# A change to a kernel

A Trainium2 kernel in raw Bass for eight cores. Each change is traced through the code before it is run; then its result is given, and at the end why.

## The inputs

From the reference program:

~~~python
kernel_name = 'mk_prb_d1_jaxref_1024_09bb2d'
def setup_inputs(seed: int = 0):
    np.random.seed(seed)
    _w = jnp.asarray
    def _L0_attn_setup():
        import jax, jax.numpy as jnp
        from jax import lax
        import numpy as np
        import math
        EMBED_DIM = 1024
        NUM_HEADS = 16
        REDUCTION = 2
        key = jax.random.key(seed)
        ks = jax.random.split(key, 11)
        B, N, C = (2, 4096, EMBED_DIM)
        s = 1.0 / math.sqrt(C)
        return {'x': jax.random.normal(ks[0], (B, N, C), jnp.float32), 'q_w': jax.random.normal(ks[1], (C, C), jnp.float32) * s, 'q_b': jax.random.normal(ks[2], (C,), jnp.float32) * s, 'k_w': jax.random.normal(ks[3], (C, C), jnp.float32) * s, 'k_b': jax.random.normal(ks[4], (C,), jnp.float32) * s, 'v_w': jax.random.normal(ks[5], (C, C), jnp.float32) * s, 'v_b': jax.random.normal(ks[6], (C,), jnp.float32) * s, 'conv_w': jax.random.normal(ks[7], (C, 1, 3), jnp.float32) * 0.5, 'conv_b': jax.random.normal(ks[8], (C,), jnp.float32) * 0.1, 'out_w': jax.random.normal(ks[9], (C, C), jnp.float32) * s, 'out_b': jax.random.normal(ks[10], (C,), jnp.float32) * s}
    _L0_attn_in = _L0_attn_setup()
    def _L0_ffn_setup():
        import jax, jax.numpy as jnp
        import numpy as np
        H = 1024
        I = 4096
        E = 4
        LN_EPS = 1e-12
        def _layer_norm(x, gamma, beta, eps=LN_EPS):
            mu = jnp.mean(x, axis=-1, keepdims=True)
            var = jnp.mean(jnp.square(x - mu), axis=-1, keepdims=True)
            return (x - mu) * jax.lax.rsqrt(var + eps) * gamma + beta
        key = jax.random.key(seed)
        ks = jax.random.split(key, 8)
        B, S = (4, 512)
        scale = 0.02
        return {'hidden_states': jax.random.normal(ks[0], (B, S, H), jnp.float32), 'W_router': jax.random.normal(ks[1], (H, E), jnp.float32) * scale, 'W1': jax.random.normal(ks[2], (E, H, I), jnp.float32) * scale, 'b1': jax.random.normal(ks[3], (E, I), jnp.float32) * scale, 'Wo': jax.random.normal(ks[4], (I, H), jnp.float32) * scale, 'bo': jax.random.normal(ks[5], (H,), jnp.float32) * scale, 'ln_gamma': jnp.ones((H,), jnp.float32), 'ln_beta': jnp.zeros((H,), jnp.float32)}
    _L0_ffn_in = _L0_ffn_setup()
    _d = {
        "L0_attn_x": _L0_attn_in["x"],
        "L0_attn_q_w": _L0_attn_in["q_w"],
        "L0_attn_q_b": _L0_attn_in["q_b"],
        "L0_attn_k_w": _L0_attn_in["k_w"],
        "L0_attn_k_b": _L0_attn_in["k_b"],
        "L0_attn_v_w": _L0_attn_in["v_w"],
        "L0_attn_v_b": _L0_attn_in["v_b"],
        "L0_attn_conv_w": _L0_attn_in["conv_w"],
        "L0_attn_conv_b": _L0_attn_in["conv_b"],
        "L0_attn_out_w": _L0_attn_in["out_w"],
        "L0_attn_out_b": _L0_attn_in["out_b"],
        "L0_ffn_W_router": _L0_ffn_in["W_router"],
        "L0_ffn_W1": _L0_ffn_in["W1"],
        "L0_ffn_b1": _L0_ffn_in["b1"],
        "L0_ffn_Wo": _L0_ffn_in["Wo"],
        "L0_ffn_bo": _L0_ffn_in["bo"],
        "L0_ffn_ln_gamma": _L0_ffn_in["ln_gamma"],
        "L0_ffn_ln_beta": _L0_ffn_in["ln_beta"],
    }
    _x0 = _d["L0_attn_x"]
    _d["L0_attn_x"] = jax.random.normal(jax.random.fold_in(jax.random.key(seed), 1), (16, 2048, 1024), dtype=_x0.dtype)
    del _x0
    return _d
~~~

## The kernel

This version passes the check below. Parts that the changes do not touch are left out, as marked.

~~~python
import numpy as np
import contextlib
import concourse.bass as bass
import concourse.mybir as mybir
from concourse.bass_utils import run_bass_kernel_spmd
F32 = mybir.dt.float32
BF16 = mybir.dt.bfloat16
I32 = mybir.dt.int32
U8 = mybir.dt.uint8
AF = mybir.ActivationFunctionType
ALU = mybir.AluOpType
AX = mybir.AxisListType
N_CORES = 8
D = 1024
CC = 8
NE = 4
NIS = 8
NH = 16
HP = NH // 2
LN1_EPS = 1e-5
LN2_EPS = 1e-12
ENGS = ("sync", "scalar", "vector", "tensor", "gpsimd")
class Sem:
    def __init__(self, handle, name):
        self.h = handle
        self.name = name
        self.n = 0
class Emitter:
    def __init__(self):
        self.ops = {e: [] for e in ENGS}
    def emit(self, eng, fn, waits=(), incs=()):
        ws = tuple((s, v) for (s, v) in waits if v and v > 0)
        for s, k in incs:
            s.n += k
        self.ops[eng].append((fn, ws, tuple(incs)))
    def run(self, eng_name, eng):
        for fn, waits, incs in self.ops[eng_name]:
            for s, v in waits:
                eng.wait_ge(s.h, v)
            instr = fn(eng) if fn is not None else None
            for s, k in incs:
                instr.then_inc(s.h, k)
def pack_inputs(inputs):
    f = np.ascontiguousarray
    d = {}
    def packT(w):
        return f(w.T.reshape(CC, 128, D).transpose(1, 0, 2).reshape(128, CC * D))
    d["qwT"] = packT(np.asarray(inputs["L0_attn_q_w"], np.float32))
    d["kwT"] = packT(np.asarray(inputs["L0_attn_k_w"], np.float32))
    d["vwT"] = packT(np.asarray(inputs["L0_attn_v_w"], np.float32))
    d["owT"] = packT(np.asarray(inputs["L0_attn_out_w"], np.float32))
    d["qb"] = f(np.asarray(inputs["L0_attn_q_b"], np.float32).reshape(CC, 128).T)
    d["kb"] = f(np.asarray(inputs["L0_attn_k_b"], np.float32).reshape(CC, 128).T)
    cw = np.asarray(inputs["L0_attn_conv_w"], np.float32).reshape(D, 3)
    d["convw"] = f(cw.reshape(CC, 128, 3).transpose(1, 0, 2).reshape(128, CC * 3))
    d["convb"] = f(np.asarray(inputs["L0_attn_conv_b"], np.float32).reshape(CC, 128).T)
    wr = np.asarray(inputs["L0_ffn_W_router"], np.float32)
    d["wr"] = f(wr.T)
    w1 = np.asarray(inputs["L0_ffn_W1"], np.float32)
    d["w1"] = f(w1.reshape(NE, CC, 128, NIS, 512).transpose(0, 3, 2, 1, 4)
                .reshape(NE * NIS, 128, 4, 1024).transpose(0, 2, 1, 3))
    b1 = np.asarray(inputs["L0_ffn_b1"], np.float32)
    d["b1"] = f(b1.reshape(NE, 32, 128).transpose(0, 2, 1).reshape(NE * 128, 32))
    wo = np.asarray(inputs["L0_ffn_Wo"], np.float32)
    d["wo"] = f(wo.reshape(NIS, 4, 128, D))
    d["rows"] = f(np.stack([
        np.asarray(inputs["L0_ffn_ln_gamma"], np.float32),
        np.asarray(inputs["L0_ffn_ln_beta"], np.float32),
        np.asarray(inputs["L0_attn_out_b"], np.float32),
        np.asarray(inputs["L0_ffn_bo"], np.float32),
        np.asarray(inputs["L0_attn_v_b"], np.float32),
    ], axis=0))
    d["eye"] = np.eye(128, dtype=np.float32)
    d["tri"] = f(np.triu(np.ones((128, 128), np.float32), 1))
    return d
class Tok:
    def __init__(self):
        self.bank = {i: [] for i in range(8)}
        self.store = []
        self.xload = []
        self.rc = []
def build_nc(seq=2048, nb=2, debug=False):
    NT = seq // 128
    KEYS = seq // 2
    NKC = KEYS // 128
    NQB = seq // 512
    NTOK = nb * seq
    TILE = 256
    NF = NTOK // TILE
    NHF = NE - 1
    NJ = NF + NHF
    NSL = 2 * NF + NHF
    UNITS = []
    for u in range(NF):
        UNITS.append(u)
        if u % (NF // NHF) == NF // NHF - 1 and u < NF - 1 and len(UNITS) - u - 1 < NHF - 1:
            UNITS.append(NF + len(UNITS) - u - 1)
    UNITS.append(NJ - 1)
    NW1SLOT = 6
    NPAIR = NQB * HP
    nc = bass.Bass("TRN2", target_bir_lowering=False)
    def din(name, shape, dt=F32):
        return nc.dram_tensor(name, shape, dt, kind="ExternalInput").ap()
    def dint(name, shape, dt):
        return nc.dram_tensor(name, shape, dt, kind="Internal").ap()
    x_d = din("x", [NTOK, D])
    out_d = nc.dram_tensor("out", [NTOK, D], F32, kind="ExternalOutput").ap()
    qwT_d, kwT_d, vwT_d, owT_d = [din(n, [128, CC * D]) for n in ("qwT", "kwT", "vwT", "owT")]
    qb_d, kb_d = din("qb", [128, CC]), din("kb", [128, CC])
    convw_d, convb_d = din("convw", [128, CC * 3]), din("convb", [128, CC])
    wr_d = din("wr", [NE, D])
    w1_d = din("w1", [NE * NIS, 4, 128, 1024])
    b1_d = din("b1", [NE * 128, 32])
    wo_d = din("wo", [NIS, 4, 128, 1024])
    rows_d = din("rows", [5, D])
    tri_d, eye_d = din("tri", [128, 128]), din("eye", [128, 128])
    scrWo = dint("scrWo", [NIS * 128, 4 * D], BF16)
    scrW1 = dint("scrW1", [NE * NIS * 128, CC * 512], BF16)
    xn_d = dint("xn_d", [NTOK + 128, D], F32)
    xa_d = dint("xa_d", [NTOK + 128, D], F32)
    st = contextlib.ExitStack()
    def sb(name, shape, dt):
        return st.enter_context(nc.sbuf_tensor(name, shape, dt))
    def mksem(name):
        return Sem(st.enter_context(nc.semaphore(name)), name)
    sCONST, sCAST, sCASTO, sROW, sRT, sRT2 = [mksem(n) for n in ("sCONST", "sCAST", "sCASTO", "sROW", "sRT", "sRT2")]
    sWQ, sWK, sWV, sWO, sWR, sVB = [mksem(n) for n in ("sWQ", "sWK", "sWV", "sWO", "sWR", "sVB")]
    sX = [mksem(f"sX{i}") for i in range(4)]
    sXN = [mksem(f"sXN{i}") for i in range(4)]
    sSTL = [mksem(f"sSTL{i}") for i in range(3)]
    sSTS = [mksem(f"sSTS{i}") for i in range(3)]
    sW1 = [mksem(f"sW1_{i}") for i in range(6)]
    sWo = [mksem(f"sWo{i}") for i in range(NIS)]
    sB1 = [mksem(f"sB1_{i}") for i in range(2)]
    sXG = [mksem(f"sXG{i}") for i in range(3)]
    sXA = [mksem(f"sXA{i}") for i in range(2)]
    sYO = [mksem(f"sYO{i}") for i in range(2)]
    sT, sSC, sV, sG = mksem("sT"), mksem("sSC"), mksem("sV"), mksem("sG")
    own = {"tensor": sT, "scalar": sSC, "vector": sV, "gpsimd": sG}
    E = Emitter()
    K = Tok()
    def op(eng, fn, waits=(), inc=True):
        E.emit(eng, fn, waits=list(waits), incs=[(own[eng], 1)] if inc else [])
        return (own[eng], own[eng].n)
    def dma(eng, fn, sem, waits=()):
        E.emit(eng, fn, waits=list(waits), incs=[(sem, 16)])
        return (sem, sem.n)
    eye_bf = sb("eye_bf", [128, 128], BF16)
    ones64 = sb("ones64", [128, 64], BF16)
    qb_sb = sb("qb_sb", [128, CC], F32)
    kb_sb = sb("kb_sb", [128, CC], F32)
    convw_sb = sb("convw_sb", [128, CC * 3], F32)
    convb_sb = sb("convb_sb", [128, CC], F32)
    texp = sb("texp", [1, NJ], I32)
    perm = sb("perm", [128, NSL], I32)
    masks_all = sb("masks_all", [128, nb * NT * NE], F32)
    lg = sb("lg", [128, NT * NE], F32)
    mtmp = sb("mtmp", [128, NT], F32)
    lst = sb("lst", [128, 4, 12], F32)
    lmv = sb("lmv", [128, 4, 2], F32)
    lrs = sb("lrs", [128, 4, 4], F32)
    mhalf = sb("mhalf", [128, 2], F32)
    b1t = sb("b1t", [128, 2, 32], F32)
    mv = sb("mv", [128, 2, 2], F32)
    bst = sb("bst", [128, 2, 12], F32)
    rsd = sb("rsd", [128, 4], F32)
    def place(name, shape, dt, off):
        with contextlib.ExitStack() as c:
            if off:
                c.enter_context(nc.sbuf_tensor("pad_" + name, [128, off], U8))
            return c.enter_context(nc.sbuf_tensor(name, shape, dt))
    def bank(name, shape, dt, at):
        with contextlib.ExitStack() as c:
            if at:
                c.enter_context(nc.psum_tensor("pad_" + name, [128, at * 512], F32))
            return c.enter_context(nc.psum_tensor(name, shape, dt))
    KB = 1024
    O_QT, O_KT, O_V, O_OW, O_QW, O_VW, O_KW, O_ROWS = [k * KB for k in (0, 32, 48, 64, 80, 96, 112, 128)]
    O_XNT = 144 * KB
    O_XNB = O_XNT + 2 * 8320
    O_P = O_XNB + 4 * KB
    O_OTP = O_P + 8 * KB
    O_RC = O_OTP + 16 * KB
    O_STG = O_RC + 2 * KB
    qT = place("qT", [128, NQB, HP, 512], BF16, O_QT)
    kT = place("kT", [128, HP, KEYS], BF16, O_KT)
    v_sb = place("v_sb", [128, NKC, D], BF16, O_V)
    ow = place("ow", [128, CC * D], BF16, O_OW)
    qw = place("qw", [128, CC * D], BF16, O_QW)
    vw = place("vw", [128, CC * D], BF16, O_VW)
    kw = place("kw", [128, CC * D], BF16, O_KW)
    wrb = place("wrb", [128, NE, D], F32, O_XNT)
    row = [place(f"row{i}", [128, D], F32, O_ROWS + i * 4 * KB) for i in range(4)]
    xnT = [place(f"xnT{i}", [128, CC, 520], BF16, O_XNT + i * 8320) for i in range(2)]
    dump = place("dump", [128, D], F32, O_XNB)
    xnb = [place(f"xnb{i}", [128, D], BF16, O_XNB + i * 2 * KB) for i in range(2)]
    vb_bc = place("vb_bc", [128, D], F32, O_P)
    ctmp = [place(f"ctmp{i}", [128, 256], F32, O_P + 4 * KB + i * KB) for i in range(4)]
    pbuf = [place(f"pbuf{i}", [128, 1024], BF16, O_P + i * 2 * KB) for i in range(4)]
    xd = [place(f"xd{i}", [128, CC, 256], BF16, O_OTP + i * 4 * KB) for i in range(2)]
    otp = [place(f"otp{i}", [128, HP, 512], BF16, O_OTP + i * 8 * KB) for i in range(2)]
    rc = place("rc", [128, 512], F32, O_RC)
    stg = [place(f"stg{i}", [128, D], F32, O_STG + i * 4 * KB) for i in range(3)]
    ps_s = [bank(f"ps_s{i}", [128, 1024], F32, 2 * i) for i in range(2)]
    ps_q = [bank(f"ps_q{i}", [128, 512], F32, i) for i in range(4)]
    ps_a = [bank(f"ps_a{i}", [128, 512], F32, 4 + 2 * i) for i in range(2)]
    ps_m = [bank(f"ps_m{i}", [128, 512], F32, 5 + 2 * i) for i in range(2)]
    ps_t = {i: bank(f"ps_t{i}", [128, CC, 128], BF16, i) for i in (5, 7)}
    m_const = None
    for dst, src in [(eye_bf, eye_d), (qb_sb, qb_d), (kb_sb, kb_d), (convw_sb, convw_d), (convb_sb, convb_d)]:
        m_const = dma("gpsimd", lambda g, d_=dst, s_=src: g.dma_start(d_[:, :], s_[:, :]), sCONST)
    op("vector", lambda v: v.memset(mhalf[:, :], -0.5))
    op("vector", lambda v: v.memset(lg[:, :], 0.0))
    m_ones = op("vector", lambda v: v.memset(ones64[:, :], 1.0))
    def load_w(dst, src, sem, waits=()):
        return dma("gpsimd", lambda g: g.dma_start(dst[:, :], src[:, :]), sem, waits)
    W = {}
    ring = {"n": 0, "free": [[], [], [], []], "xnb": [[], []]}
    tile_in = {}
    xn_at, xnt_at = {}, {}
    q_last, kv_last, conv_last = {}, {}, {}
    def a_load(gt):
        s_ = ring["n"] % 4
        ring["n"] += 1
        m = dma("sync", lambda s, s_=s_: s.dma_start(row[s_][:, :], x_d[gt * 128:(gt + 1) * 128, :]),
                sX[s_], ring["free"][s_])
        tile_in[gt] = [s_, m]
    def a_stats(gt):
        s_, m = tile_in[gt]
        for h in range(2):
            m2 = op("vector", lambda v, h_=h: v.bn_stats(
                lst[:, s_, 6 * h_:6 * h_ + 6], row[s_][:, h_ * 512:(h_ + 1) * 512]), [m])
        m = op("vector", lambda v: v.bn_aggr(lmv[:, s_, :], lst[:, s_, :]), [m2])
        m = op("vector", lambda v: v.tensor_scalar(
            lrs[:, s_, 0:1], lmv[:, s_, 1:2], LN1_EPS, None, op0=ALU.add), [m])
        m = op("gpsimd", lambda g: g.tensor_tensor(
            lrs[:, s_, 1:2], lrs[:, s_, 0:1], mhalf[:, 0:1], op=ALU.pow), [m])
        m = op("gpsimd", lambda g: g.tensor_scalar(
            lrs[:, s_, 2:3], lmv[:, s_, 0:1], lrs[:, s_, 1:2], -1.0, op0=ALU.mult, op1=ALU.mult), [m])
        tile_in[gt].append(m)
    def a_norm(gt):
        s_, _, m = tile_in[gt]
        x2 = gt % 2
        m2 = op("scalar", lambda s: s.activation(
            xnb[x2][:, :], row[s_][:, :], AF.Identity, bias=lrs[:, s_, 2:3], scale=lrs[:, s_, 1:2]),
            [m] + ring["xnb"][x2] + ([K.router] if gt >= NT else []))
        m1 = op("gpsimd", lambda g: g.tensor_scalar(
            row[s_][:, :], row[s_][:, :], lrs[:, s_, 1:2], lrs[:, s_, 2:3], op0=ALU.mult, op1=ALU.add), [m2])
        xn_at[gt] = dma("sync", lambda s: s.dma_start(xn_d[gt * 128:(gt + 1) * 128, :], row[s_][:, :]),
                        sXN[s_], [m1])
        ring["free"][s_] = [xn_at[gt]]
        tile_in[gt].append(m2)
    def a_transpose(gt, at):
        b, t = divmod(gt, NT)
        blk, q = t // 4, t % 4
        x2, dst = gt % 2, xnT[(t // 4) % 2]
        gb = b * NQB + blk
        m2 = tile_in[gt][3]
        for cc in range(CC):
            m = op("tensor", lambda t_, c=cc: t_.transpose(
                ps_t[at][:, c, :], xnb[x2][:, c * 128:(c + 1) * 128], eye_bf[:, :]),
                ([m2, m_const] + K.bank[at]) if cc == 0 else [], inc=cc == CC - 1)
        ring["xnb"][x2] = [m]
        w = [m]
        if gb >= 2:
            w.append(q_last[gb - 2])
        if b:
            w.append(K.router)
        me = op("vector", lambda v: v.tensor_copy(dst[:, :, 8 + q * 128:8 + (q + 1) * 128], ps_t[at][:, :, :]), w)
        K.bank[at] = [me]
        if q == 3:
            xnt_at[gb] = me
# ... lines 273 to 275 left out
    def acc_bank():
        r = qr[0] % 4
        qr[0] += 1
        return r
    xd_free = [[], []]
    conv_m = {}
    tap = [[], []]
    def conv(b, blk, cc):
        x = xnT[blk % 2]
        i = cc % 2
        gb = b * NQB + blk
        w = [xnt_at[gb], m_const]
        if cc == 0:
            if blk == 0:
                conv_m["edge", gb] = op("vector", lambda v: v.memset(x[:, :, 7:8], 0.0), w)
            else:
                conv_m["edge", gb] = op("vector", lambda v: v.tensor_copy(
                    x[:, :, 7:8], xnT[(blk - 1) % 2][:, :, 519:520]), w)
            w = w + xd_free[blk % 2] + ([pv_last[b - 1]] if b else [])
        w.append(conv_m["edge", gb])
        m = op("scalar", lambda s: s.activation(
            ctmp[2 * i][:, :], x[:, cc, 7:518:2], AF.Identity, bias=convb_sb[:, cc:cc + 1],
            scale=convw_sb[:, 3 * cc:3 * cc + 1]), w + tap[i])
        m = op("vector", lambda v: v.scalar_tensor_tensor(
            ctmp[2 * i + 1][:, :], x[:, cc, 8:519:2], convw_sb[:, 3 * cc + 1:3 * cc + 2], ctmp[2 * i][:, :],
            op0=ALU.mult, op1=ALU.add), [m])
        tap[i] = [m]
        conv_m[gb] = op("vector", lambda v: v.scalar_tensor_tensor(
            xd[blk % 2][:, cc, :], x[:, cc, 9:520:2], convw_sb[:, 3 * cc + 2:3 * cc + 3], ctmp[2 * i + 1][:, :],
            op0=ALU.mult, op1=ALU.add), [m])
    def q_group(b, blk, oc):
        gb = b * NQB + blk
        r = acc_bank()
        for cc in range(CC):
            m = op("tensor", lambda t, c=cc: t.matmul(
                ps_q[r][:, :], qw[:, c * D + oc * 128:c * D + (oc + 1) * 128], xnT[blk % 2][:, c, 8:520],
                start=(c == 0), stop=(c == CC - 1)),
                ([W["q"], xnt_at[gb]] + K.bank[r]) if cc == 0 else [], inc=cc == CC - 1)
        q_last[gb] = m
        w = [m, m_const] + ([s_last[(b - 1, blk)]] if b else [])
        qev[(b, blk)] = op("scalar", lambda s: s.activation(
            qT[:, blk, oc, :], ps_q[r][:, :], AF.Identity, bias=qb_sb[:, oc:oc + 1]), w)
        K.bank[r] = [qev[(b, blk)]]
    def k_group(b, blk, oc):
        gb = b * NQB + blk
        r = acc_bank()
        for cc in range(CC):
            m = op("tensor", lambda t, c=cc: t.matmul(
                ps_q[r][:, 0:256], kw[:, c * D + oc * 128:c * D + (oc + 1) * 128], xd[blk % 2][:, c, :],
                start=(c == 0), stop=(c == CC - 1)),
                ([W["k"], conv_m[gb]] + K.bank[r]) if cc == 0 else [], inc=cc == CC - 1)
        kv_last["k", gb] = m
        w = [m, m_const] + ([s_last[(b - 1, NQB - 1)]] if b else [])
        kev[(b, blk)] = op("scalar", lambda s: s.activation(
            kT[:, oc, blk * 256:(blk + 1) * 256], ps_q[r][:, 0:256], AF.Identity, bias=kb_sb[:, oc:oc + 1]), w)
        K.bank[r] = [kev[(b, blk)]]
    def v_group(b, blk, kt, oh):
        gb = b * NQB + blk
        r = acc_bank()
        for cc in range(CC):
            m = op("tensor", lambda t, c=cc: t.matmul(
                ps_q[r][:, :], xd[blk % 2][:, c, kt * 128:(kt + 1) * 128],
                vw[:, c * D + oh * 512:c * D + (oh + 1) * 512], start=(c == 0), stop=(c == CC - 1)),
                ([W["v"], conv_m[gb]] + K.bank[r]) if cc == 0 else [], inc=cc == CC - 1)
        kv_last["v", gb] = m
        xd_free[blk % 2] = [m]
        w = [m, W["vb"]] + ([pv_last[b - 1]] if b else [])
        vev[(b, blk)] = op("vector", lambda v: v.tensor_tensor(
            v_sb[:, 2 * blk + kt, oh * 512:(oh + 1) * 512], ps_q[r][:, :],
            vb_bc[:, oh * 512:(oh + 1) * 512], op=ALU.add), w)
        K.bank[r] = [vev[(b, blk)]]
    def project(b, order, todo):
        W["vb"] = dma("sync", lambda s: s.dma_start(vb_bc[:, :], rows_d[4:5, :].broadcast_to([128, D])), sVB,
                      [pv_last[b - 1]] if b else [])
        for kind, blk in order:
            for i in range(4 if kind == "v" else 8):
                for fn in todo.get((kind, blk, i), []):
                    fn()
                if kind == "q":
# ... lines 355 to 365 left out
        def fetch(t):
            s_ = ring["n"] % 4
            ring["n"] += 1
            gt = b * NT + t
            got[t] = (s_, dma("sync", lambda s: s.dma_start(row[s_][:, :], xn_d[gt * 128:(gt + 1) * 128, :]),
                              sX[s_], ring["free"][s_] + [xn_at[gt]]))
# ... lines 372 to 388 left out
        K.router = me
# ... lines 390 to 403 left out
        K.masks = m
    cast = {"n": 0}
    def cast_piece():
        p, h = divmod(cast["n"], 2)
        cast["n"] += 1
        if p < NIS:
            dst, src, sem = scrWo[p * 128:(p + 1) * 128, :], wo_d[p, 2 * h:2 * h + 2, :, :], sCASTO
        else:
            i = p - NIS
            dst, src, sem = scrW1[i * 128:(i + 1) * 128, :], w1_d[i, 2 * h:2 * h + 2, :, :], sCAST
        dma("gpsimd", lambda g: g.dma_start(
            dst.rearrange("p (b c) -> p b c", c=1024)[:, 2 * h:2 * h + 2, :],
            src.rearrange("b p c -> p b c")), sem, [(sT, sT.n)])
    stn = [0]
    stg_free = [[], [], []]
    out_x = {}
    otp_at, op_last = {}, {}
    def load_out_x(gt):
        s_ = stn[0] % 3
        stn[0] += 1
        out_x[gt] = (s_, dma("sync", lambda s: s.dma_start(stg[s_][:, :], x_d[gt * 128:(gt + 1) * 128, :]),
                             sSTL[s_], stg_free[s_]))
    def out_unit(b, qb, u, si):
        tt, oh = divmod(u, 2)
        gt = b * NT + qb * 4 + tt
        for oc in range(CC):
# ... lines 430 to 434 left out
        s_, mx = out_x[gt]
# ... lines 436 to 441 left out
    def flush_stores():
        for gt in K.xload:
            load_out_x(gt)
        K.xload = []
        for b, gt, s_, m in K.store:
            stg_free[s_] = [dma("sync", lambda s, g_=gt, s_=s_: s.dma_start(
                xa_d[g_ * 128:(g_ + 1) * 128, :], stg[s_][:, :]), sSTS[s_], [m])]
            if gt + 3 < (b + 1) * NT:
                K.xload.append(gt + 3)
        K.store = []
    def attention(b, side):
        NG = NPAIR * NKC
# ... lines 454 to 469 left out
        def expo(g):
            w = [s_at[g]]
            if g >= 4:
                w.append(pv_at[g - 4])
            elif g == 0:
                w = w + [vev[(b, NQB - 1)], conv_m[b * NQB + NQB - 1]]
            e_at[g] = op("scalar", lambda s: s.activation(
                pbuf[g % 4][:, :], ps_s[g % 2][:, :], AF.Exp, scale=0.125), w)
        def values(g):
            P, kc = divmod(g, NKC)
            qb, hp = divmod(P, HP)
            si = P % 2
            w = [e_at[g]]
# ... lines 483 to 486 left out
            for h in range(2):
                op("tensor", lambda t, h_=h: t.matmul(
                    ps_a[si][64 * h_:64 * (h_ + 1), :], v_sb[:, kc, (2 * hp + h_) * 64:(2 * hp + h_ + 1) * 64],
                    pbuf[g % 4][:, h_ * 512:(h_ + 1) * 512], start=(kc == 0), stop=(kc == NKC - 1)),
                    w if h == 0 else [], inc=False)
            for h in range(2):
                m = op("tensor", lambda t, h_=h: t.matmul(
                    ps_m[si][64 * h_:64 * (h_ + 1), :], ones64[:, :],
                    pbuf[g % 4][:, h_ * 512:(h_ + 1) * 512], start=(kc == 0), stop=(kc == NKC - 1)),
                    inc=h == 1)
            pv_at[g] = m
            pv_last[b] = m
            if kc == NKC - 1:
                m = op("vector", lambda v: v.reciprocal(rc[:, :], ps_m[si][:, :]), [m] + K.rc)
                K.bank[5 + 2 * si] = [m]
                w = [m]
                if qb >= 2:
                    w.append(op_last[(b, qb - 2)])
                elif b:
                    w = w + [op_last[(b - 1, NQB - 2 + qb)], kv_last["v", b * NQB + NQB - 1]]
                else:
                    w.append(kv_last["v", b * NQB + NQB - 1])
                m = op("vector", lambda v: v.tensor_tensor(
                    otp[qb % 2][:, hp, :], ps_a[si][:, :], rc[:, :], op=ALU.mult), w)
                K.bank[4 + 2 * si] = [m]
                otp_at[(b, qb)] = m
                K.rc = [m]
        scores(0)
        scores(1)
        for g in range(NG):
            P, kc = divmod(g, NKC)
            qb, hp = divmod(P, HP)
            if kc == 0 and 2 <= P <= 26 - 3 * b or kc == 4 and P % 4 == 0 and 4 <= P <= 24 - 4 * b:
                cast_piece()
            if kc == 0 and P == 4:
                for t in range(3):
                    load_out_x(b * NT + t)
            expo(g)
            if g + 2 < NG:
                scores(g + 2)
            if kc == 5 and qb >= 1:
                out_unit(b, qb - 1, hp, (P + 1) % 2)
            if kc == 1:
                flush_stores()
            side(P, kc)
            values(g)
        for i in range(4):
            K.bank[i] = [e_at[NG - 1]]
    def out_tail(b):
        def unit(u):
            out_unit(b, NQB - 1, u, u % 2)
            flush_stores()
        return [lambda u_=u: unit(u_) for u in range(2 * 4)]
    def route():
        NTT = nb * NT
        NM = NTT * NE
        at = [O_KW]
        def rsb(name, shape, dt=F32):
            t = place("rt_" + name, shape, dt, at[0])
            at[0] += (shape[1] * 4 + 31) // 32 * 32
            return t
        tri = rsb("tri", [128, 128])
# ... lines 549 to 564 left out
        ohr = place("rt_ohr", [128, NTT, 3, NSL], BF16, O_ROWS + 8 * KB)
        def dve(fn, waits=()):
            return op("vector", fn, list(waits) + [(sV, sV.n)])
        m0 = kv_last["k", nb * NQB - 1]
        m_tri = dma("sync", lambda s: s.dma_start(tri[:, :], tri_d[:, :]), sRT, [m0, (sV, sV.n)])
# ... lines 570 to 582 left out
        for dst, src in [(xn_d[NTOK:NTOK + 128, :], zero[:, :]),
                         (xa_d[NTOK:NTOK + 128, :], zero[:, :])]:
# ... lines 585 to 592 left out
        K.bank[a] = [dve(lambda v: v.tensor_copy(tot[:, :], pp[:, 1, :]))]
# ... lines 594 to 604 left out
        inc = cum[cur]
        last = NM - NE
        SH = TILE.bit_length() - 1
        yield "cum"
        def c(k, e=None):
            return cnt[:, k * NE:(k + 1) * NE] if e is None else cnt[:, k * NE + e:k * NE + e + 1]
        NFULL, SPARE, FBASE = [cnt[:, 10 * NE + i:10 * NE + i + 1] for i in range(3)]
        HALVES, FULL, ODD, FPRE, OPRE, OBASE, FSLOT, FROWS, SHIFT = range(1, 10)
# ... lines 613 to 621 left out
        for k, src in ((FPRE, FULL), (OPRE, ODD)):
# ... lines 623 to 641 left out
        def pool(fn):
            return op("gpsimd", fn, [m_base, (sG, sG.n)])
# ... lines 644 to 652 left out
        K.texp = pool(lambda g: g.tensor_copy(texp[:, :], ex))
# ... lines 654 to 672 left out
        def over(ap, n, m):
            return ap.rearrange("p (t o) -> p t o", o=1).broadcast_to([128, n, m])
        def under(ap, n, m):
            return ap.rearrange("p (o t) -> p o t", o=1).broadcast_to([128, n, m])
        yield "slot"
        H = NTT // 2
# ... lines 679 to 696 left out
        K.bank[a] = [dve(lambda v: v.tensor_copy(slot[:, :], pq[:, :]), [m])]
# ... lines 698 to 702 left out
        K.perm = dve(lambda v: v.tensor_copy(perm[:, :], slot[:, 0:NSL]))
# ... lines 704 to 709 left out
    it = place("ff_it", [128, 3, 4, TILE], BF16, O_XNT + 8 * KB)
# ... lines 711 to 715 left out
    py = bank("ff_py", [128, 4, 512], F32, 4)
    def row_bc(i):
        return rows_d[i:i + 1, :].broadcast_to([128, D])
    M = {}
    def ffn_rows():
        free = [t for f in stg_free for t in f]
        for dst, i in ((gam, 0), (bet, 1), (bo, 3)):
            M["rows"] = dma("sync", lambda s, d_=dst, i_=i: s.dma_start(d_[:, :], row_bc(i_)), sROW, free)
        M["rows"] = dma("sync", lambda s: s.dma_start(xa[:, 0, :], row_bc(2)), sROW, [pv_last[nb - 1]])
        M["bet"] = op("vector", lambda v: v.tensor_tensor(bet[:, :], bet[:, :], xa[:, 0, :], op=ALU.add), [M["rows"]])
# ... lines 726 to 731 left out
    def halves(j):
        return range(2 if UNITS[j] < NF else 1)
    def col(j, a):
        u = UNITS[j]
        q = 2 * u + a if u < NF else NF + u
        return perm[:, q:q + 1]
    def since(table, j, a, step, *more):
        j -= step
        while j >= 0:
            if (j, a) + more in table:
                return [table[(j, a) + more]]
            j -= step
        return []
    def by_expert(s, table, base, rows, step):
        q = s.alloc_register()
        s.reg_mul(q, ereg[0], step)
        s.reg_add(q, q, base)
        at = s.snap(q, donate=True, min_val=base, max_val=(NE - 1) * step + base)
        view = table[0:rows, :]
        return q, bass.AP(tensor=view.tensor, offset=at, ap=view.ap)
    def dyn_load(s, dst, table, base, step):
        q, src = by_expert(s, table, base, 128, step)
        d = s.dma_start(dst, src)
        s.free_register(q)
        return d
    def read_expert(s, j):
        if 0 not in ereg:
            ereg[0] = s.alloc_register("tile_expert")
        return s.reg_load(ereg[0], texp[0:1, UNITS[j]:UNITS[j] + 1])
    def load_w1(k):
# ... lines 762 to 764 left out
        if i == 0:
            E.emit("sync", lambda s, j_=j: read_expert(s, j_), waits=[K.texp] if j == 0 else [])
            E.emit("sync", lambda s, j_=j: dyn_load(
                s, b1t[:, j_ % 2, :].bitcast(U8), b1_d.bitcast(U8), 0, 128 * 128),
                waits=[gel[(j - 2, NIS - 1, 1)]] if j >= 2 else [], incs=[(sB1[j % 2], 16)])
            b1_ld[j] = (sB1[j % 2], sB1[j % 2].n)
        E.emit("sync", lambda s, i_=i, sl_=sl: dyn_load(
            s, w1[:, sl_, :].bitcast(U8), scrW1.bitcast(U8), i_ * 128 * CC * 1024, NIS * 128 * CC * 1024),
            waits=[u_done[divmod(k - NW1SLOT, NIS)]] if k >= NW1SLOT else [
                (sCAST, sCAST.n), K.perm if k >= 4 else kv_last["v", nb * NQB - 1], K.pads],
            incs=[(sW1[sl], 16)])
        w1_ld[k] = (sW1[sl], sW1[sl].n)
    def gather_x(j):
        for a in halves(j):
            w = since(xr_free, j, a, 3) if j >= 3 else [K.perm, K.pads] + [(q, q.n) for q in sXN]
            if j == 2:
                w.append(op_last[(nb - 1, NQB - 2)])
            E.emit("gpsimd", lambda g, j_=j, a_=a: g.indirect_dma_start(
                xr[j_ % 3][:, a_, :], None, xn_d[:, :],
                bass.IndirectOffsetOnAxis(col(j_, a_), 0)),
                waits=w, incs=[(sXG[j % 3], 16)])
        xr_ld[j] = (sXG[j % 3], sXG[j % 3].n)
    def gather_a(j, a):
        w = since(xa_free, j, a, 1) if j >= 1 else [M["bet"]] + [(q, q.n) for q in sSTS]
        E.emit("gpsimd", lambda g, j_=j, a_=a: g.indirect_dma_start(
            xa[:, a_, :], None, xa_d[:, :],
            bass.IndirectOffsetOnAxis(col(j_, a_), 0)),
            waits=w, incs=[(sXA[a], 16)])
        xa_ld[(j, a)] = (sXA[a], sXA[a].n)
    def cast_x(j, a):
        c_done[(j, a)] = op("scalar", lambda s: s.copy(xb[:, a, :], xr[j % 3][:, a, :]),
                            [xr_ld[j]] + (since(t_done, j, a, 1) if j else [K.router]))
    def transpose_x(j, a):
        w = [c_done[(j, a)]] + K.bank[3]
        for cc in range(CC):
            E.emit("tensor", lambda t, j_=j, a_=a, c=cc: t.transpose(
                ptr[:, c, :], xb[:, a_, c * 128:(c + 1) * 128], eye_bf[:, :]),
                waits=w if cc == 0 else [], incs=[(sT, 1)] if cc == CC - 1 else [])
        t_done[(j, a)] = (sT, sT.n)
        w = [t_done[(j, a)]]
        if j >= 2:
            w.append(u_done[(j - 2, NIS - 1)])
        E.emit("vector", lambda v, j_=j, a_=a: v.tensor_copy(
            xg[:, j_ % 2, :, a_ * 128:(a_ + 1) * 128], ptr[:, :, :]), waits=w, incs=[(sV, 1)])
        tev[(j, a)] = (sV, sV.n)
        K.bank[3] = [tev[(j, a)]]
    def up(j, i):
        k = j * NIS + i
        n = 128 * len(halves(j))
        for h in range(2):
# ... lines 815 to 818 left out
            for q in range(2):
                ic = 2 * h + q
                for cc in range(CC):
                    E.emit("tensor", lambda t, r_=r, q_=q, ic_=ic, c=cc, j_=j, sl=k % NW1SLOT: t.matmul(
                        pu[r_][:, q_, 0:n], w1[:, sl, c * 512 + ic_ * 128:c * 512 + (ic_ + 1) * 128],
                        xg[:, j_ % 2, c, 0:n], start=(c == 0), stop=(c == CC - 1)),
                        waits=w if (q == 0 and cc == 0) else [],
                        incs=[(sT, 1)] if (q == 1 and cc == CC - 1) else [])
            m = (sT, sT.n)
            u_done[(j, i)] = m
            for q in range(2):
# ... lines 830 to 835 left out
                E.emit("scalar", lambda s, r_=r, q_=q, ic_=ic, i_=i, j_=j, k_=k: s.activation(
                    it[:, k_ % 3, ic_, 0:n], pu[r_][:, q_, 0:n], AF.Gelu,
                    bias=b1t[:, j_ % 2, i_ * 4 + ic_:i_ * 4 + ic_ + 1]),
                    waits=w, incs=[(sSC, 1)] if q == 1 else [])
            gel[(j, i, h)] = (sSC, sSC.n)
            K.bank[r] = [(sSC, sSC.n)]
        if k + NW1SLOT < NJ * NIS:
            load_w1(k + NW1SLOT)
    def down(j, i):
        k = j * NIS + i
        for a in halves(j):
            for oh in range(2):
                for ic in range(4):
# ... lines 849 to 855 left out
                    E.emit("tensor", lambda t, a_=a, o=oh, ic_=ic, i_=i, k_=k: t.matmul(
                        py[:, 2 * a_ + o, :], it[:, k_ % 3, ic_, a_ * 128:(a_ + 1) * 128],
                        wo[:, i_, ic_ * D + o * 512:ic_ * D + (o + 1) * 512],
                        start=(i_ == 0 and ic_ == 0), stop=(i_ == NIS - 1 and ic_ == 3)),
                        waits=w, incs=[(sT, 1)] if (a == halves(j)[-1] and oh == 1 and ic == 3) else [])
        d_done[(j, i)] = (sT, sT.n)
    def finish(j):
        p = j % 2
        def v1(fn, waits=()):
            E.emit("vector", fn, waits=waits, incs=[(sV, 1)])
            return (sV, sV.n)
        for a in halves(j):
# ... lines 868 to 874 left out
        for a in halves(j):
# ... lines 876 to 884 left out
            E.emit("gpsimd", lambda g, a_=a: g.tensor_tensor(
                rsd[:, 2 + a_:3 + a_], rsd[:, a_:a_ + 1], mhalf[:, a_:a_ + 1], op=ALU.pow),
                waits=[m], incs=[(sG, 1)])
            rs[a] = (sG, sG.n)
        for a in halves(j):
# ... lines 890 to 896 left out
            E.emit("gpsimd", lambda g, y_=y, j_=j, a_=a: g.indirect_dma_start(
                out_d[:, :], bass.IndirectOffsetOnAxis(col(j_, a_), 0), y_, None,
                bounds_check=NTOK - 1, oob_is_err=False), waits=[m], incs=[(sYO[p], 16)])
            sc_out[(j, a)] = (sYO[p], sYO[p].n)
            if j + 1 < NJ and a in halves(j + 1):
# ... lines 902 to 908 left out
    def load_wo(i):
        w = s_last[(nb - 1, min(i, NQB - 1))] if i < 6 else pv_last[nb - 1]
        wo_ld[i] = dma("gpsimd", lambda g: g.dma_start(wo[:, i, :], scrWo[i * 128:(i + 1) * 128, :]), sWo[i],
                       [w, (sCASTO, sCASTO.n)])
    def ffn(tail):
        for a in range(2):
            transpose_x(0, a)
        for j in range(NJ):
            for i in range(NIS):
                up(j, i)
                if j == 0 and i < 3:
                    for fn in tail[3 * i:3 * i + 3]:
                        fn()
                    if i == 2:
                        ffn_rows()
                        for i_ in range(3, NIS):
                            load_wo(i_)
                        for j_ in range(2):
                            gather_a(0, j_)
# ... lines 928 to 933 left out
                elif i >= 2 or i >= 1 and j >= 1:
                    down(j, i - 1)
                if i in (4, 6) and j + 1 < NJ and (i - 4) // 2 in halves(j + 1):
                    transpose_x(j + 1, (i - 4) // 2)
                if i in (3, 5) and j + 1 < NJ and (i - 3) // 2 in halves(j + 1):
                    cast_x(j + 1, (i - 3) // 2)
        down(NJ - 1, NIS - 1)
        finish(NJ - 1)
    def later(todo, at, fn):
        todo.setdefault(at, []).append(fn)
    for t in range(4):
        a_load(t)
    W["q"] = load_w(qw, qwT_d, sWQ)
    a_stats(0)
    for t in range(6):
        if t >= 2:
            a_transpose(t - 2, (5, 7)[t % 2])
        if t < 3:
            a_stats(t + 1)
        if t >= 4:
            a_stats(t)
        a_norm(t)
        if t < 4:
            a_load(t + 4)
    W["k"] = load_w(kw, kwT_d, sWK, [W["q"]])
    todo = {}
    for t in range(2):
        later(todo, ("q", 0, t), lambda t_=t: a_stats(6 + t_))
    for blk, tr, nrm in ((1, (("q", 0, 1), ("q", 0, 3), ("q", 0, 5), ("q", 0, 7)), None),
                         (2, (("k", 1, 0), ("k", 1, 3), ("k", 1, 6), ("v", 1, 1)), (("k", 0, 2), ("k", 0, 4))),
                         (3, (("k", 2, 1), ("k", 2, 4), ("k", 2, 7), ("v", 2, 1)), (("q", 2, 2), ("q", 2, 5)))):
        for t in range(2):
            if nrm:
                later(todo, nrm[t], lambda g_=4 * blk + t: a_norm(g_))
        for t in range(4):
            later(todo, tr[t], lambda g_=4 * blk + t, t_=t: a_transpose(g_, (5, 7)[t_ % 2]))
            if t < 2:
                later(todo, tr[t], lambda g_=4 * blk + t + 2: a_norm(g_))
    for t in range(4):
        later(todo, ("q", 1, t), lambda t_=t: a_load(8 + t_))
        later(todo, ("q", 1, 4 + t), lambda t_=t: a_stats(8 + t_))
        later(todo, ("k", 1, (1, 2, 4, 6)[t]), lambda t_=t: a_load(12 + t_))
        later(todo, (("q", 2, 0), ("q", 2, 3), ("q", 2, 6), ("k", 2, 0))[t], lambda t_=t: a_stats(12 + t_))
    for c in range(CC):
        for blk, at in ((0, ("q", 0, c)), (1, ("k", 0, c)), (2, ("q", 2, c)), (3, ("q", 3, c))):
            later(todo, at, lambda b_=blk, c_=c: conv(0, b_, c_))
    def next_w(name, dst, src, sem, after):
        W[name] = load_w(dst, src, sem, [W[after]])
    later(todo, ("q", 1, 0), lambda: next_w("v", vw, vwT_d, sWV, "k"))
    later(todo, ("k", 1, 0), lambda: next_w("o", ow, owT_d, sWO, "v"))
    for at in (("q", 2, 2), ("q", 2, 6), ("k", 2, 2), ("k", 2, 6), ("v", 2, 1), ("q", 3, 0), ("q", 3, 2), ("q", 3, 4),
               ("q", 3, 6), ("k", 3, 2)):
        later(todo, at, cast_piece)
    project(0, [("q", 0), ("q", 1), ("k", 0), ("v", 0), ("k", 1), ("v", 1),
                ("q", 2), ("k", 2), ("v", 2), ("q", 3), ("k", 3), ("v", 3)], todo)
    r0 = router(0)
    def product(P, kc):
        return P >= 3 and kc in ((2, 6) if P < HP else (2, 3, 6))
    def side0(P, kc):
        if P == 0 and kc == 2 or P == 2 and kc == 3:
            next(r0)
        elif product(P, kc) and "k1" not in M and not next(r0, False):
            M["k1"] = True
            for t in range(4):
                a_load(NT + t)
        gt = NT + P - (NPAIR - 5)
        if kc == 4 and P >= NPAIR - 5 and P < NPAIR - 1:
            a_stats(gt)
        elif kc == 4 and P == NPAIR - 1:
            a_norm(gt - 1)
        if kc == 3 and P >= NPAIR - 4 and P < NPAIR - 1:
            a_norm(gt - 1)
        elif kc == 6 and P >= NPAIR - 4:
            a_transpose(gt - 1, 5 + 2 * ((P + 1) % 2))
            a_load(gt + 3)
    attention(0, side0)
    todo = {}
    for blk in range(NQB):
        groups = [("q", blk, g) for g in range(8)] + [("k", blk, g) for g in range(8)] + [("v", blk, g) for g in range(4)]
        for c in range(CC):
            later(todo, groups[c], lambda b_=blk, c_=c: conv(1, b_, c_))
        for t in range(4):
            gt = NT + 4 * (blk + 1) + t
            if blk < NQB - 1:
                later(todo, groups[(2, 6, 9, 11)[t]], lambda g_=gt: a_stats(g_))
# ... lines 1019 to 1022 left out
    for blk in range(NQB):
        for at in (("q", blk, 4), ("k", blk, 0), ("k", blk, 6)):
# ... lines 1025 to 1030 left out
        K.at = 5 + 2 * ((P + 1) % 2)
# ... lines 1032 to 1062 left out
    ffn(out_tail(1))
    E.emit("sync", None, waits=[(sYO[0], sYO[0].n), (sYO[1], sYO[1].n)])
    with nc.Block() as blk:
        blk.sync(lambda e: E.run("sync", e))
# ... lines 1067 to 1072 left out
    return nc
def kernel(**inputs):
    x = np.asarray(inputs["L0_attn_x"], dtype=np.float32)
    seq = int(x.shape[1])
# ... lines 1077 to 1086 left out
    return np.concatenate(outs, axis=0)
# ... lines 1088 to 1091 left out
~~~

## The check

Each version is built for the chip and then run in the instruction-level simulator with its race detector on. The run must end, and the outputs must be finite and agree with the reference within bounds. A version can fail by a data race, a semaphore race, a deadlock, NaN or inf, wrong values, a read of memory that it has not written, or a refusal by the build. The simulator fills memory that was never written with NaN and refuses most reads of bytes that still belong to an earlier tile. The race detector takes semaphore waits and drains, with what follows from them, as order. Queue order serves between TensorE's matmuls and transposes, except in the row-tile case below; on another engine it does not order a compute instruction's write after an earlier compute instruction's read, whatever the distance. It also counts as data races, when nothing orders them, two engines on one PSUM bank and 32-partition quadrant, reads included; two matmuls from different row tiles of one tiling mode into one bank and quadrant; and two Pool instructions in which different Q7 cores both read or both write the same 16 partitions, the cores being counted from each operand's start partition. A wait on an engine's compute instruction covers its earlier compute instructions. Most reads of SBUF or PSUM bytes last written under another tensor's name are refused, padding included.

## Change 1, to the kernel above

~~~diff
--- before.py
+++ after.py
@@ -44,7 +44,7 @@
     f = np.ascontiguousarray
     d = {}
     def packT(w):
-        return f(w.T.reshape(CC, 128, D).transpose(1, 0, 2).reshape(128, CC * D))
+        return f(w.T.reshape(CC, 128, D))
     d["qwT"] = packT(np.asarray(inputs["L0_attn_q_w"], np.float32))
     d["kwT"] = packT(np.asarray(inputs["L0_attn_k_w"], np.float32))
     d["vwT"] = packT(np.asarray(inputs["L0_attn_v_w"], np.float32))
@@ -105,7 +105,7 @@
         return nc.dram_tensor(name, shape, dt, kind="Internal").ap()
     x_d = din("x", [NTOK, D])
     out_d = nc.dram_tensor("out", [NTOK, D], F32, kind="ExternalOutput").ap()
-    qwT_d, kwT_d, vwT_d, owT_d = [din(n, [128, CC * D]) for n in ("qwT", "kwT", "vwT", "owT")]
+    qwT_d, kwT_d, vwT_d, owT_d = [din(n, [CC, 128, D]) for n in ("qwT", "kwT", "vwT", "owT")]
     qb_d, kb_d = din("qb", [128, CC]), din("kb", [128, CC])
     convw_d, convb_d = din("convw", [128, CC * 3]), din("convb", [128, CC])
     wr_d = din("wr", [NE, D])
@@ -124,9 +124,10 @@
     def mksem(name):
         return Sem(st.enter_context(nc.semaphore(name)), name)
     sCONST, sCAST, sCASTO, sROW, sRT, sRT2 = [mksem(n) for n in ("sCONST", "sCAST", "sCASTO", "sROW", "sRT", "sRT2")]
-    sWQ, sWK, sWV, sWO, sWR, sVB = [mksem(n) for n in ("sWQ", "sWK", "sWV", "sWO", "sWR", "sVB")]
-    sX = [mksem(f"sX{i}") for i in range(4)]
-    sXN = [mksem(f"sXN{i}") for i in range(4)]
+    sWV, sWO, sWR, sVB = [mksem(n) for n in ("sWV", "sWO", "sWR", "sVB")]
+    sWP = [mksem(f"sWP{i}") for i in range(CC)]
+    sX = [mksem(f"sX{i}") for i in range(8)]
+    sXN = [mksem(f"sXN{i}") for i in range(8)]
     sSTL = [mksem(f"sSTL{i}") for i in range(3)]
     sSTS = [mksem(f"sSTS{i}") for i in range(3)]
     sW1 = [mksem(f"sW1_{i}") for i in range(6)]
@@ -156,9 +157,9 @@
     masks_all = sb("masks_all", [128, nb * NT * NE], F32)
     lg = sb("lg", [128, NT * NE], F32)
     mtmp = sb("mtmp", [128, NT], F32)
-    lst = sb("lst", [128, 4, 12], F32)
-    lmv = sb("lmv", [128, 4, 2], F32)
-    lrs = sb("lrs", [128, 4, 4], F32)
+    lst = sb("lst", [128, 8, 12], F32)
+    lmv = sb("lmv", [128, 8, 2], F32)
+    lrs = sb("lrs", [128, 8, 4], F32)
     mhalf = sb("mhalf", [128, 2], F32)
     b1t = sb("b1t", [128, 2, 32], F32)
     mv = sb("mv", [128, 2, 2], F32)
@@ -189,8 +190,11 @@
     qw = place("qw", [128, CC * D], BF16, O_QW)
     vw = place("vw", [128, CC * D], BF16, O_VW)
     kw = place("kw", [128, CC * D], BF16, O_KW)
+    qwf = place("qwf", [128, CC * D], F32, O_VW)
+    kwf = place("kwf", [128, CC * D], F32, O_V)
     wrb = place("wrb", [128, NE, D], F32, O_XNT)
-    row = [place(f"row{i}", [128, D], F32, O_ROWS + i * 4 * KB) for i in range(4)]
+    row = [place(f"row{i}", [128, D], F32, o) for i, o in enumerate(
+        [O_ROWS + 4 * KB * k for k in range(4)] + [O_STG + 4 * KB * k for k in range(3)] + [O_OTP + 12 * KB])]
     xnT = [place(f"xnT{i}", [128, CC, 520], BF16, O_XNT + i * 8320) for i in range(2)]
     dump = place("dump", [128, D], F32, O_XNB)
     xnb = [place(f"xnb{i}", [128, D], BF16, O_XNB + i * 2 * KB) for i in range(2)]
@@ -213,15 +217,31 @@
     op("vector", lambda v: v.memset(lg[:, :], 0.0))
     m_ones = op("vector", lambda v: v.memset(ones64[:, :], 1.0))
     def load_w(dst, src, sem, waits=()):
-        return dma("gpsimd", lambda g: g.dma_start(dst[:, :], src[:, :]), sem, waits)
+        return dma("gpsimd", lambda g: g.dma_start(
+            dst.rearrange("p (c d) -> p c d", c=CC), src.rearrange("c p d -> p c d")), sem, waits)
     W = {}
-    ring = {"n": 0, "free": [[], [], [], []], "xnb": [[], []]}
+    piece = {}
+    def load_piece(name, dst, src, c):
+        piece[name, c] = dma("sync", lambda s: s.dma_start(
+            dst[:, c * D:(c + 1) * D], src[c, :, :]), sWP[c])
+    def cast_w(name, dst, src, c, waits=()):
+        o, i = dst[:, c * D:(c + 1) * D], src[:, c * D:(c + 1) * D]
+        eng = ("vector", "scalar", "gpsimd")[c % 3]
+        if eng == "scalar":
+            m = op(eng, lambda s: s.copy(o, i), [piece[name, c]] + list(waits))
+        else:
+            m = op(eng, lambda e: e.tensor_copy(o, i), [piece[name, c]] + list(waits))
+        W[name] = W.get(name, []) + [m]
+    ring = {"n": 0, "free": [[] for _ in range(8)], "xnb": [[], []]}
     tile_in = {}
     xn_at, xnt_at = {}, {}
     q_last, kv_last, conv_last = {}, {}, {}
     def a_load(gt):
-        s_ = ring["n"] % 4
-        ring["n"] += 1
+        if gt < NT:
+            s_ = gt % 8
+        else:
+            s_ = ring["n"] % 4
+            ring["n"] += 1
         m = dma("sync", lambda s, s_=s_: s.dma_start(row[s_][:, :], x_d[gt * 128:(gt + 1) * 128, :]),
                 sX[s_], ring["free"][s_])
         tile_in[gt] = [s_, m]
@@ -310,7 +330,7 @@
             m = op("tensor", lambda t, c=cc: t.matmul(
                 ps_q[r][:, :], qw[:, c * D + oc * 128:c * D + (oc + 1) * 128], xnT[blk % 2][:, c, 8:520],
                 start=(c == 0), stop=(c == CC - 1)),
-                ([W["q"], xnt_at[gb]] + K.bank[r]) if cc == 0 else [], inc=cc == CC - 1)
+                (W["q"] + [xnt_at[gb]] + K.bank[r]) if cc == 0 else [], inc=cc == CC - 1)
         q_last[gb] = m
         w = [m, m_const] + ([s_last[(b - 1, blk)]] if b else [])
         qev[(b, blk)] = op("scalar", lambda s: s.activation(
@@ -323,7 +343,7 @@
             m = op("tensor", lambda t, c=cc: t.matmul(
                 ps_q[r][:, 0:256], kw[:, c * D + oc * 128:c * D + (oc + 1) * 128], xd[blk % 2][:, c, :],
                 start=(c == 0), stop=(c == CC - 1)),
-                ([W["k"], conv_m[gb]] + K.bank[r]) if cc == 0 else [], inc=cc == CC - 1)
+                (W["k"] + [conv_m[gb]] + K.bank[r]) if cc == 0 else [], inc=cc == CC - 1)
         kv_last["k", gb] = m
         w = [m, m_const] + ([s_last[(b - 1, NQB - 1)]] if b else [])
         kev[(b, blk)] = op("scalar", lambda s: s.activation(
@@ -505,7 +525,7 @@
                 elif b:
                     w = w + [op_last[(b - 1, NQB - 2 + qb)], kv_last["v", b * NQB + NQB - 1]]
                 else:
-                    w.append(kv_last["v", b * NQB + NQB - 1])
+                    w = w + [kv_last["v", b * NQB + NQB - 1]] + ring["free"][7]
                 m = op("vector", lambda v: v.tensor_tensor(
                     otp[qb % 2][:, hp, :], ps_a[si][:, :], rc[:, :], op=ALU.mult), w)
                 K.bank[4 + 2 * si] = [m]
@@ -520,6 +540,7 @@
                 cast_piece()
             if kc == 0 and P == 4:
                 for t in range(3):
+                    stg_free[t] = stg_free[t] + ring["free"][4 + t]
                     load_out_x(b * NT + t)
             expo(g)
             if g + 2 < NG:
@@ -943,23 +964,31 @@
         todo.setdefault(at, []).append(fn)
     for t in range(4):
         a_load(t)
-    W["q"] = load_w(qw, qwT_d, sWQ)
+    for c in range(CC):
+        load_piece("q", qwf, qwT_d, c)
+    for t in range(4, 8):
+        a_load(t)
+    for c in range(CC):
+        load_piece("k", kwf, kwT_d, c)
+    wcast = {2: (0, 2), 3: (1, 3, 5), 4: (4, 6), 5: (7,)}
     a_stats(0)
     for t in range(6):
         if t >= 2:
             a_transpose(t - 2, (5, 7)[t % 2])
+        for c in wcast.get(t, ()):
+            cast_w("q", qw, qwf, c)
         if t < 3:
             a_stats(t + 1)
-        if t >= 4:
-            a_stats(t)
-        a_norm(t)
         if t < 4:
-            a_load(t + 4)
-    W["k"] = load_w(kw, kwT_d, sWK, [W["q"]])
+            a_norm(t)
     todo = {}
+    for t in range(4):
+        later(todo, ("q", 0, (0, 1, 3, 4)[t]), lambda t_=t: a_stats(4 + t_))
     for t in range(2):
-        later(todo, ("q", 0, t), lambda t_=t: a_stats(6 + t_))
-    for blk, tr, nrm in ((1, (("q", 0, 1), ("q", 0, 3), ("q", 0, 5), ("q", 0, 7)), None),
+        later(todo, ("q", 0, (1, 2)[t]), lambda t_=t: a_norm(4 + t_))
+    for c in range(CC):
+        later(todo, ("q", 0, c) if c < 4 else ("q", 1, c - 4), lambda c_=c: cast_w("k", kw, kwf, c_, W["q"]))
+    for blk, tr, nrm in ((1, (("q", 0, 3), ("q", 0, 4), ("q", 0, 6), ("q", 0, 7)), None),
                          (2, (("k", 1, 0), ("k", 1, 3), ("k", 1, 6), ("v", 1, 1)), (("k", 0, 2), ("k", 0, 4))),
                          (3, (("k", 2, 1), ("k", 2, 4), ("k", 2, 7), ("v", 2, 1)), (("q", 2, 2), ("q", 2, 5)))):
         for t in range(2):
@@ -978,9 +1007,9 @@
         for blk, at in ((0, ("q", 0, c)), (1, ("k", 0, c)), (2, ("q", 2, c)), (3, ("q", 3, c))):
             later(todo, at, lambda b_=blk, c_=c: conv(0, b_, c_))
     def next_w(name, dst, src, sem, after):
-        W[name] = load_w(dst, src, sem, [W[after]])
-    later(todo, ("q", 1, 0), lambda: next_w("v", vw, vwT_d, sWV, "k"))
-    later(todo, ("k", 1, 0), lambda: next_w("o", ow, owT_d, sWO, "v"))
+        W[name] = load_w(dst, src, sem, after)
+    later(todo, ("q", 0, 2), lambda: next_w("v", vw, vwT_d, sWV, W["q"]))
+    later(todo, ("k", 1, 0), lambda: next_w("o", ow, owT_d, sWO, W["k"] + [W["v"]]))
     for at in (("q", 2, 2), ("q", 2, 6), ("k", 2, 2), ("k", 2, 6), ("v", 2, 1), ("q", 3, 0), ("q", 3, 2), ("q", 3, 4),
                ("q", 3, 6), ("k", 3, 2)):
         later(todo, at, cast_piece)
~~~

### Trace

1. The hunks, in order.
- `packT` returns `[CC, 128, D]`; the four weight DRAM tensors take that shape.
- `sWQ`, `sWK` go; `sWP[0..7]` come; `sX`, `sXN` grow to 8.
- `lst`, `lmv`, `lrs` grow to 8 slots.
- New fp32 `qwf` at `O_VW` and `kwf` at `O_V`, 32 KiB each; `row` gains four slots at `O_STG` (three) and `O_OTP + 12 KB`.
- `load_w` uses 3-D patterns; `load_piece` (sync DMA on `sWP[c]`) and `cast_w` (vector, scalar, gpsimd) are new; `a_load` uses slot `gt % 8` for batch 0.
- `q_group`, `k_group` wait on the lists `W["q"]`, `W["k"]`.
- The `otp` write of batch 0 waits on `ring["free"][7]`; `stg_free[t]` gains `ring["free"][4 + t]`.
- The prologue loads rows 0..3, eight q pieces, rows 4..7, eight k pieces; the q casts follow `wcast`; stats, norms, k casts and transposes are rescheduled.
- `next_w` takes a wait list; `vw` loads after `W["q"]`, `ow` after `W["k"] + [W["v"]]`.

2. Layout and operands. `w.T.reshape(CC, 128, D)[c, p, d]` is the element that the old packing put at `[p, c*D + d]`. `load_piece` writes it to `dst[:, c * D:(c + 1) * D]`, and `load_w` maps `"c p d -> p c d"` onto `"p (c d) -> p c d"`. Partitions stay in dim 0 on the SBUF side. The sync DMA is fp32 to fp32, so no cast is asked of HWDGE; the casting loads of `vw` and `ow` stay on gpsimd. All three cast engines work SBUF to SBUF. The values land where the matmuls expect them.

3. Placement. `qwf` covers 96 to 128 KiB, which is `vw` (96 to 112) and `kw` (112 to 128). `kwf` covers 48 to 80 KiB, which is `v_sb` (48 to 64) and `ow` (64 to 80). `row[4..6]` are the bytes of `stg[0..2]`. `row[7]` is `O_OTP` + 12 to 16 KiB, the upper half of `otp[1]`, clear of `xd[0]` and `xd[1]` (0 to 8 KiB). No placed tensor reaches past the old end. The small tensors grow by 192 + 32 + 64 = 288 bytes; the total cannot be formed, since FFN placements are left out.

4. The semaphore `sWP[c]`. Both loads use it:
`piece[name, c] = dma("sync", lambda s: s.dma_start(dst[:, c * D:(c + 1) * D], src[c, :, :]), sWP[c])`. No `waits` argument is passed. The emitter's count gives:
- c = 0: `piece["q", 0] = (sWP[0], 16)`, `piece["k", 0] = (sWP[0], 32)`.
- c = 4: `(sWP[4], 16)` and `(sWP[4], 32)`.
- c = 7: `(sWP[7], 16)` and `(sWP[7], 32)`.

5. What stands on the sync queue between the two DMAs of one semaphore? The queue holds 4 row loads, 8 q pieces, 4 row loads, 8 k pieces. Each row load waits on `ring["free"][s_]`, which is `[]` for all eight slots at that point. So twenty-four DMAs are issued with no wait at all. The first wait on that queue is the `xn_d` store of `a_norm(0)`, emitted after `load_piece("k", kwf, kwT_d, 7)`.

6. Can the wait for 16 be met by anything but the q piece? At t = 2, `cast_w("q", qw, qwf, 0)` on vector waits `sWP[0] >= 16`, and `cast_w("q", qw, qwf, 2)` on gpsimd waits `sWP[2] >= 16`. At t = 3, c = 1 on scalar waits `sWP[1] >= 16`. At t = 5, c = 7 on scalar waits `sWP[7] >= 16`. The k piece adds its 16 to the same semaphore, and nothing makes its issue follow the q piece's completion or the cast's wait. The Trainium skill, page "DMA: Bandwidth & Descriptors", states that completion is not FIFO per issuing engine, and that with two DMAs in flight on one semaphore the later one's early increments can fill the count before the first has landed. A value of 16 is therefore reachable from the q piece, the k piece or a mix. This holds for all eight c, and the missing order does not depend on timing. The earlier code gave `qw` and `kw` a semaphore each and chained the second with `[W["q"]]`; both protections left with the removed lines. This is a semaphore race.

7. The k casts wait `sWP[c] >= 32`, which needs both DMAs in full, so that wait is unambiguous. They write `kw`, which overlays `qwf` pieces 4 to 7 (112 KiB onward). Is the write ordered after those reads? The wait list is `W["q"]`, complete with eight casts after t = 5 (`0,2,1,3,5,4,6,7`). It includes the same-engine casts as semaphore waits, so the overwrite is ordered.

8. `vw` over `qwf` pieces 0 to 3: `next_w("v", ..., W["q"])` at `("q", 0, 2)` waits on all eight q casts, which closes it. `ow` over `kwf` pieces 4 to 7: emitted at `("k", 1, 0)`, after the last k cast at `("q", 1, 3)`, and waits `W["k"]`. `v_sb` over `kwf` pieces 0 to 3: the vector add waits on the v matmul `m`, which follows the `k_group(0, 0, ·)` matmuls in TensorE queue order, and those waited on all of `W["k"]`. The chain closes the hazard.

9. Emission order of block 1. Stats 4, 5, 6, 7 sit at `("q",0,0)`, `1`, `3`, `4`; norms 4, 5 at `1`, `2`; transposes 4..7 at `3`, `4`, `6`, `7`, with norm 6 after transpose 4 and norm 7 after transpose 5. At each shared key the stats entry was appended first, so `a_norm` finds three items in `tile_in`. `a_norm(4)` waits `ring["xnb"][0]`, set by `a_transpose(2)` at t = 4; `a_norm(6)` sees the value from transpose 4. The cast added between `a_transpose` and `a_stats` on vector touches only `qw` and `qwf`.

10. Row slots. Tiles 8..11 reuse slots 0..3 with `ring["free"]` set by norms 0..3; tiles 12..15 reuse slots 4..7, loaded from `("k",1,1)` on, after norms 4..7. `sX[s]` goes 16 then 32, and the second load waits on the `xn_d` store, which follows the stats that consumed 16. That reuse is ordered, in contrast to `sWP`. The router's `fetch` starts at `ring["n"] = 0`, slots 0..3, with `ring["free"]`. `stg[t]` loads wait on the stores of tiles 12..14, and the `otp` write for `qb` 0 and 1 of batch 0 waits on the store of tile 15. In `gather_x`, all eight `sXN` have nonzero counts.

11. Cycles. The k casts wait on DMAs issued without waits and on q casts emitted earlier. The gpsimd load of `vw` waits on casts emitted in the prologue. No wait points forward in any printed queue. Parts of `project`, `router` and `out_unit` are left out and are not judged.

12. Weighing. The overlays of steps 7, 8 and 10 close on printed waits. The one open fault is step 6: two unordered DMAs share each `sWP[c]`, and the q cast waits on half of their total. It is met in the prologue at the first q cast, before any projection matmul. A data race on `qwf` would be its consequence, since the read is not tied to the q piece's landing, and ranks second. The forecast is a semaphore race on `sWP`.

Verdict before the run: it fails with a semaphore race (chance of passing: 4 in 100).

### Result

The version failed with a semaphore race.

~~~text
SemaphoreRace: Pool (I-24628) waits for semaphore $112 sWP2 >= 16, which can be met by SP (I-52) (incremented it to 16) and also by SP (I-64) (incremented it to 32): on hardware the wait may pass after either.
~~~

## Trying a fix

Step 6 found this fault. In the message `sWP2 >= 16` is the Pool wait of `cast_w("q", qw, qwf, 2)`; I-52 and I-64, both on SP, are the q and k pieces with c = 2. A repair can give each piece its own semaphore, for all eight c; ordering the k loads behind the q casts would hold up the sync queue.

~~~diff
--- before.py
+++ after.py
@@ -126,5 +126,5 @@
     sCONST, sCAST, sCASTO, sROW, sRT, sRT2 = [mksem(n) for n in ("sCONST", "sCAST", "sCASTO", "sROW", "sRT", "sRT2")]
     sWV, sWO, sWR, sVB = [mksem(n) for n in ("sWV", "sWO", "sWR", "sVB")]
-    sWP = [mksem(f"sWP{i}") for i in range(CC)]
+    sWP = [mksem(f"sWP{i}") for i in range(2 * CC)]
     sX = [mksem(f"sX{i}") for i in range(8)]
     sXN = [mksem(f"sXN{i}") for i in range(8)]
@@ -224,5 +224,5 @@
     def load_piece(name, dst, src, c):
         piece[name, c] = dma("sync", lambda s: s.dma_start(
-            dst[:, c * D:(c + 1) * D], src[c, :, :]), sWP[c])
+            dst[:, c * D:(c + 1) * D], src[c, :, :]), sWP[c + (CC if name == "k" else 0)])
     def cast_w(name, dst, src, c, waits=()):
         o, i = dst[:, c * D:(c + 1) * D], src[:, c * D:(c + 1) * D]
~~~

Each of the sixteen `sWP` semaphores then gains one count of 16 from one DMA, so every cast's wait has a single meaning. The k casts wait for 16 on their own semaphores and still carry `W["q"]` for the overlay. Eight semaphores more make 75 declared by the printed lines. No space or queue order changes. The printed reuses of `sX` and `sXN` are ordered; the remaining risk is a fault in left-out lines that the first one hid. Chance of passing: 91 in 100.

The patched version passed the check.

The pass confirms that a semaphore for each piece removes the race and that no second fault that the check reports was hidden behind it; the patched version was not run on a chip. The patch cures the fault: 16 on a semaphore now means that its one piece has landed. It adds no wait, keeps the unwaited issue of both weights and costs eight semaphores. The printed reuses of `sX` and `sXN` need no mending.

## Why change 1 failed

A wait for at least a count is refused when an increment that it did not count can meet it in place of one that it counted and is ordered neither after the wait nor after the increments that it counted. Here the k piece's increment is that one, and the message names both pieces. Before the change `sWQ` and `sWK` had one DMA each, the second behind `[W["q"]]`. By the Trainium skill, page "DMA: Bandwidth & Descriptors", each engine's increment lands after its own earlier writes, so the chip's hazard is a mix of both DMAs' increments while part of `qwf` is still unwritten.

The trace in hindsight. The forecast was right. Step 6 decided it, on the counts of steps 4 and 5, which recount correctly.

One phrase of step 6 is false for the chip: 16 is "reachable from the q piece, the k piece or a mix". With both 128-partition DMAs on all 16 engines, an engine's k increment follows its q writes, so the q piece or a mix remains. The phrase does match the message.

Step 12 placed the race at "the first q cast", c = 0 on vector; the message names another cast, with the same cause. The failing run settled nothing about steps 7 to 10. The patched version kept those overlays and slot reuses and passed, which agrees with the order that these steps find. Step 8's `v_sb` chain rests partly on left-out lines of `project`.

To carry over. When a change splits a load into pieces and indexes their semaphores by piece alone, list every DMA that increments each semaphore. A wait below the total holds if the later DMA is issued behind a wait that shows the earlier one complete, such as a wait on its consumer; otherwise wait for the total or give each DMA in flight its own semaphore.
